# A change to a kernel

A Trainium2 kernel in raw Bass. Each change is traced through the code before it is run; then its result is given, and at the end why.

## The inputs

From the reference program:

~~~python
kernel_name = 'mk_vit_tower_cls_d4_tok_img1024_r4_820176'
~~~

The reference program's inputs, by name, type and shape:

~~~text
x: float32 [32, 3, 128, 128]
cls_tok: float32 [1, 1, 256]
L0_tok_W: float32 [256, 768]
L0_tok_b: float32 [256]
L0_attn_w_qkv: float32 [3072, 256]
L0_attn_w_proj: float32 [256, 1024]
L0_attn_b_proj: float32 [256]
L0_ffn_w1: float32 [256, 1024]
L0_ffn_b1: float32 [1024]
L0_ffn_w2: float32 [1024, 256]
L0_ffn_b2: float32 [256]
L1_attn_ln_gamma: float32 [256]
L1_attn_ln_beta: float32 [256]
L1_attn_w_qkv: float32 [3072, 256]
L1_attn_w_out: float32 [256, 1024]
L1_attn_b_out: float32 [256]
L1_ffn_Wg: float32 [256, 8]
L1_ffn_W1: float32 [8, 256, 512]
L1_ffn_W2: float32 [8, 256, 512]
L1_ffn_W3: float32 [8, 512, 256]
L2_attn_w_disp: float32 [256, 256]
L2_attn_b_disp: float32 [256]
L2_attn_w_val: float32 [256, 256]
L2_attn_b_val: float32 [256]
L2_attn_rel_pos_emb: float32 [32, 16]
L2_attn_w_state: float32 [16, 16]
L2_attn_b_state: float32 [16]
L2_attn_w_strain: float32 [16, 16]
L2_attn_b_strain: float32 [16]
L2_attn_w_state_i: float32 [16, 16]
L2_attn_w_state_j: float32 [16, 16]
L2_attn_w_pos: float32 [16, 16]
L2_attn_w_bond_out: float32 [16, 1]
L2_attn_b_bond_out: float32 [1]
L2_attn_w_damage: float32 [16, 16]
L2_attn_b_damage: float32 [16]
L2_attn_w_damage_out: float32 [16, 1]
L2_attn_b_damage_out: float32 [1]
L2_attn_w_cproj: float32 [256, 256]
L2_attn_b_cproj: float32 [256]
L2_ffn_wg: float32 [256, 16]
L2_ffn_bg: float32 [16]
L2_ffn_w1: float32 [16, 256, 64]
L2_ffn_b1: float32 [16, 64]
L2_ffn_w2: float32 [16, 64, 256]
L2_ffn_b2: float32 [16, 256]
L2_ffn_gamma: float32 [256]
L2_ffn_beta: float32 [256]
L3_attn_W_attn: float32 [256, 768]
L3_attn_b_attn: float32 [768]
L3_attn_W_proj: float32 [256, 256]
L3_attn_b_proj: float32 [256]
L3_ffn_Wg: float32 [256, 8]
L3_ffn_bg: float32 [8]
L3_ffn_W1: float32 [8, 256, 256]
L3_ffn_b1: float32 [8, 256]
L3_ffn_W2: float32 [8, 256, 256]
L3_ffn_b2: float32 [8, 256]
~~~

## The kernel

This version passes the check below. Parts that the changes do not touch are left out, as marked.

~~~python
import concourse.bass as bass
from concourse import mybir
from contextlib import ExitStack
f32 = mybir.dt.float32
bf16 = mybir.dt.bfloat16
ACT = mybir.ActivationFunctionType
ALU = mybir.AluOpType
AX = mybir.AxisListType
B, NPATCH, S, D = 32, 64, 65, 256
T = B * S
KC = D // 128
GS = 4
GT = GS * S
NG = B // GS
FT = 416
NF = T // FT
# ... lines 17 to 35 left out
    return ap.rearrange("p a b -> p (a b)")
def steps(nc, k, st, n):
    g = st.enter_context(nc.Fori(0, n))
# ... lines 39 to 53 stand in the diff
            @block.sync
            def _(sp):
                loads(sp)
        @block.tensor
        def _(pe):
            def mean(t):
                if t >= 2:
                    pe.wait_ge(k.centred, t - 1)
                for c in range(KC):
                    mm = nc.tensor.matmul(sums[t % 2][:, 0:FT], k.MEAN[:, :], src[:, c, cols[t]],
# ... lines 64 to 93 stand in the diff
                    for c in range(KC):
                        nc.scalar.activation(dst[:, c, cols[t]], dst[:, c, cols[t]], ACT.Identity,
                                             scale=affine[:, c:c + 1],
                                             bias=affine[:, KC + c:KC + c + 1]).then_inc(k.shifted, 1)
# ... lines 98 to 120 stand in the diff
    with ExitStack() as st:
        P = st.enter_context(nc.sbuf_tensor("patches", [128, 6, B * NPATCH], f32))
        WT = st.enter_context(nc.sbuf_tensor("tok_w", [128, 6, D], f32))
        block = st.enter_context(nc.Block())
# ... lines 125 to 127 left out
        def _(sp):
# ... lines 129 to 134 left out
            for dst, src in k.small_loads:
                sp.dma_start(dst, src).then_inc(k.small, 16)
# ... lines 137 to 139 left out
        def _(pool):
            nc.gpsimd.memset(k.MEAN[:, :], 1.0 / D).then_inc(k.consts, 1)
            nc.gpsimd.memset(k.ONES[:, :], 1.0).then_inc(k.consts, 1)
# ... lines 143 to 159 left out
        def _(act):
            act.wait_ge(k.tok_w, 48)
            for g in range(NG):
                for m in range(KC):
                    n = g * KC + m
                    act.wait_ge(k.filled, n + 1)
                    nc.scalar.activation(Hs[:, m, g * GS:(g + 1) * GS, 1:S],
                                         k.ps[n % 4][:, 0:G].rearrange("p (b s) -> p b s", s=NPATCH),
                                         ACT.Identity, bias=k.TOKB[:, m:m + 1]).then_inc(k.evicted, 1)
        @block.vector
        def _(dve):
            dve.wait_ge(k.tok_w, 48)
            for m in range(KC):
                nc.vector.tensor_copy(Hs[:, m, :, 0], k.CLS[:, m:m + 1].to_broadcast([128, B])).then_inc(k.centred, 1)
    nc.all_engine_barrier(sems_to_clear=k.step_sems)
HALF_TILES = 8 + GS
SLOT_TILES = [range(0, 3), range(3, 6), range(6, 8), range(8, 10), range(10, 12), range(12, 14), range(14, 16),
              range(16, 18), range(18, 20), range(20, 22), range(22, 24)]
NU = 2 * GS
def qkv_tile(t):
    half, r = 1 - t // HALF_TILES, t % HALF_TILES
    if r < 8:
        return half, (r // 4) * 8 + 4 * half + r % 4, None
    return half, None, r - 8
# ... lines 184 to 199 left out
def attention_fixed_point(nc, k):
    W = 2 * GT
    wsem, wcount = k.attn_loaded[0]
    with ExitStack() as st:
        def sb(name, shape, dt=f32):
            return st.enter_context(nc.sbuf_tensor(name, shape, dt))
        X = [sb("a0_x", [128, KC, GT]), sb("a0_x_next", [128, KC, GT])]
        QK = sb("a0_qk", [128, 16, GT])
        V = sb("a0_v", [S, GS, INNER])
# ... lines 209 to 240 left out
        def move(dve, i, t):
            _, n, w = qkv_place(QK, V, t)
            dve.wait_ge(k.signed, i + 1)
            nc.vector.scalar_tensor_tensor(C[0:n, i % 4, 0:w], SG[0:n, i % 4, 0:w], -HALF, C[0:n, i % 4, 0:w],
                                           ALU.mult, ALU.add).then_inc(k.moved, 1)
        def rounds(dve, i, t):
            dst, n, w = qkv_place(QK, V, t)
            dve.wait_ge(k.moved, i + 1)
            nc.vector.tensor_scalar(dst, C[0:n, i % 4, 0:w], MAGIC, -MAGIC, ALU.add, ALU.add).then_inc(k.rounded, 1)
# ... lines 250 to 280 left out
        def step(g, block, more):
# ... lines 282 to 348 left out
            def _(act):
                for u in range(NU + 3):
# ... lines 351 to 364 left out
                    if 1 <= u <= NU:
                        v = u - 1
                        act.wait_ge(k.summed, v + 1)
                        if v >= 1:
                            act.wait_ge(k.inverted, v)
                        nc.scalar.activation(LD[:, :].rearrange("p (r c) -> p r c", r=2), Sc[v % 2][0:S, :, 0:GT],
                                             ACT.Ln).then_inc(k.logged, 1)
                    if u < NU:
                        act.wait_ge(k.score_done, u + 1)
                        if u >= 2:
                            act.wait_ge(k.multiplied, u - 1)
                            act.wait_ge(k.summed, u - 1)
                        nc.scalar.activation(E[:, u % 2], SC[:, u % 2], ACT.Exp, scale=1.0 / QK8).then_inc(k.exped, 1)
                    if 1 <= u <= NU:
                        act.wait_ge(k.logged, v + 1)
                        if v >= 2:
                            act.wait_ge(k.multiplied, v - 1)
                        nc.scalar.activation(RD[:, v % 2], LD[:, :], ACT.Exp, scale=-1.0).then_inc(k.inverted, 1)
# ... lines 383 to 390 left out
            def _(dve):
# ... lines 392 to 399 left out
                for u in range(NU + 3):
# ... lines 401 to 414 left out
                    if 2 <= u <= NU + 1:
                        v = u - 2
                        pr = PR[:, v % 2]
                        dve.wait_ge(k.inverted, v + 1)
                        if v >= 2:
                            dve.wait_ge(k.weighted, v - 1)
                        nc.vector.tensor_tensor(pr, E[:, v % 2], RD[:, v % 2], ALU.mult).then_inc(k.multiplied, 1)
# ... lines 422 to 426 left out
                    if 2 <= u <= NU + 1:
                        dve.wait_ge(k.multiplied, v + 1)
# ... lines 429 to 436 left out
                    if u >= 3:
# ... lines 438 to 440 left out
                        nc.vector.scalar_tensor_tensor(CO[:, :], SO[:, :], -HALF, CO[:, :], ALU.mult,
# ... lines 442 to 449 left out
                for m in range(KC):
# ... lines 451 to 454 left out
                    nc.vector.scalar_tensor_tensor(C[:, m, 0:GT], SG[:, m, 0:GT], -HALF, C[:, m, 0:GT], ALU.mult,
# ... lines 456 to 466 left out
def ffn_piecewise(nc, k):
    NH = 8
    wsem, wcount = k.ffn0_loaded
    with ExitStack() as st:
        def sb(name, shape):
            return st.enter_context(nc.sbuf_tensor(name, shape, f32))
        SH = sb("f0_shifted", [128, 2, FT])
        XQ = sb("f0_rounded", [128, 2, FT])
        XS = sb("f0_left", [128, 2, FT])
# ... lines 476 to 480 left out
        g, block = steps(nc, k, st, NF)
# ... lines 482 to 500 left out
        def _(act):
            for m in range(NH):
                act.wait_ge(k.floored, m + 1)
# ... lines 504 to 506 left out
                nc.scalar.activation(Y0[:, m % 2], XS[:, m % 2], ACT.Gelu).then_inc(k.gelu0, 1)
                nc.scalar.activation(Y1[:, m % 2], XS[:, m % 2], ACT.Gelu, bias=k.EPS[:, 1:2]).then_inc(k.gelu1, 1)
        @block.gpsimd
        def _(pool):
            for m in range(NH):
                pool.wait_ge(k.gelu0, m + 1)
                pool.wait_ge(k.gelu1, m + 1)
                if m >= 2:
                    pool.wait_ge(k.multiplied, m - 1)
                nc.gpsimd.tensor_tensor(DY[:, m % 2], Y1[:, m % 2], Y0[:, m % 2], ALU.subtract).then_inc(k.subtracted, 1)
        @block.vector
        def _(dve):
            def segment(m):
# ... lines 520 to 523 left out
                                        ALU.add).then_inc(k.evicted, 1)
                dve.wait_ge(k.evicted, m + 1)
                nc.vector.tensor_scalar(XQ[:, m % 2], SH[:, m % 2], -FMAGIC, None, ALU.add).then_inc(k.quantised, 1)
                nc.vector.tensor_scalar(SH[:, m % 2], SH[:, m % 2], -FMAGIC, -SFLOOR, ALU.add, ALU.add).then_inc(k.moved, 1)
                dve.wait_ge(k.moved, m + 1)
                nc.vector.tensor_scalar(XS[:, m % 2], SH[:, m % 2], SMAGIC, -SMAGIC, ALU.add, ALU.add).then_inc(k.floored, 1)
                dve.wait_ge(k.quantised, m + 1)
                dve.wait_ge(k.floored, m + 1)
                nc.vector.tensor_tensor(XQ[:, m % 2], XQ[:, m % 2], XS[:, m % 2], ALU.subtract).then_inc(k.offset, 1)
            def interpolate(m):
                dve.wait_ge(k.subtracted, m + 1)
                dve.wait_ge(k.offset, m + 1)
                nc.vector.scalar_tensor_tensor(DY[:, m % 2], XQ[:, m % 2], 4.0, DY[:, m % 2], ALU.mult,
                                               ALU.mult).then_inc(k.multiplied, 1)
                dve.wait_ge(k.multiplied, m + 1)
# ... lines 539 to 553 left out
def attention_softmax(nc, k):
    W = 2 * GT
    wsem, wcount = k.attn_loaded[1]
    with ExitStack() as st:
        def sb(name, shape, dt=f32):
            return st.enter_context(nc.sbuf_tensor(name, shape, dt))
        X = [sb("a1_x", [128, KC, GT]), sb("a1_x_next", [128, KC, GT])]
        QK = sb("a1_qk", [128, 16, GT])
        V = sb("a1_v", [S, GS, INNER])
# ... lines 563 to 574 left out
        def evict(act, i, t):
            dst, n, w = qkv_place(QK, V, t)
            act.wait_ge(k.filled, i + 1)
            nc.scalar.activation(dst, lin[i % 3][0:n, 0:w], ACT.Copy).then_inc(k.evicted, 1)
# ... lines 579 to 594 left out
        def step(g, block, more):
            Hg = k.H[:, :, bass.ds(g * GT, GT)]
            slots = SLOT_TILES if more else SLOT_TILES[:5] + [range(0)] * 6
# ... lines 598 to 603 left out
            def _(pe):
# ... lines 605 to 611 left out
                for u in range(NU + 3):
                    todo = list(slots[u])
                    if u < NU:
# ... lines 615 to 617 left out
                        if u >= 2:
                            pe.wait_ge(k.copied, u - 1)
# ... lines 620 to 636 left out
                    if 2 <= u <= NU + 1:
                        v = u - 2
                        h, s = v // GS, v % GS
                        pe.wait_ge(k.copied, v + 1)
# ... lines 641 to 653 left out
                pe.wait_ge(k.copied, NU)
# ... lines 655 to 663 left out
            def _(act):
# ... lines 665 to 671 left out
                for u in range(NU + 3):
                    todo = list(slots[u])
                    if u >= 3:
# ... lines 675 to 677 left out
                        nc.scalar.activation(OT[:, 4 * h:4 * h + 4, s * S:(s + 1) * S],
                                             PV[:, 0:GT].rearrange("p (j c) -> p j c", j=4), ACT.Copy).then_inc(k.out_done, 1)
# ... lines 680 to 683 left out
                    if 1 <= u <= NU:
# ... lines 685 to 688 left out
                        nc.scalar.activation(PT[:, v % 2].rearrange("p (r c) -> p r c", r=2), Sc[v % 2][0:S, :, 0:GT],
                                             ACT.Copy).then_inc(k.copied, 1)
                    qkv(todo[1:])
            @block.vector
            def _(dve):
                nc.vector.tensor_copy(X[0][:, :, :], k.XN[:, :, bass.ds(g * GT, GT)]).then_inc(k.xg, 1)
                for u in range(NU + 1):
                    if u < NU:
# ... lines 697 to 707 left out
                        nc.vector.tensor_tensor(sm, sm, MX[:, u % 2].unsqueeze(2).to_broadcast([S, 8, S]),
                                                ALU.subtract).then_inc(k.centred, 1)
# ... lines 710 to 712 left out
                        nc.vector.reciprocal(SUM[:, u % 2], SUM[:, u % 2]).then_inc(k.inverted, 1)
                        dve.wait_ge(k.inverted, u + 1)
                        nc.vector.tensor_tensor(sm, sm, SUM[:, u % 2].unsqueeze(2).to_broadcast([S, 8, S]),
                                                ALU.mult).then_inc(k.probs, 1)
# ... lines 717 to 726 left out
def gates(nc, k, kind, E, WG, bias, store):
# ... lines 728 to 730 left out
    with ExitStack() as st:
        def sb(name, shape):
            return st.enter_context(nc.sbuf_tensor(f"{name}_{k.gates}", shape, f32))
# ... lines 734 to 750 left out
        def _(pe):
            pe.wait_ge(k.gate_w, 16 * k.gate_loads)
# ... lines 753 to 770 left out
        def _(dve):
# ... lines 772 to 794 left out
            if kind == "top2":
# ... lines 796 to 798 left out
                nc.vector.tensor_tensor(M2[:, :], M2[:, :], M1[:, :], ALU.subtract).then_inc(k.centred, 1)
# ... lines 800 to 806 left out
            else:
                link(nc.vector.reduce_max(M1[:, :], L[:, :, :], AX.X))
                nc.vector.tensor_tensor(L[:, :, :], L[:, :, :], per_expert(M1[:, :]), ALU.subtract).then_inc(k.centred, 1)
# ... lines 810 to 862 left out
def experts(nc, k, kind, E, store, weights, WIDTH, NF1):
# ... lines 864 to 866 left out
    with ExitStack() as st:
        def sb(name, shape):
            return st.enter_context(nc.sbuf_tensor(f"{name}_{k.mixtures}", shape, f32))
# ... lines 870 to 948 left out
        def _(dve):
            for n in range(2 * NF + 1):
                if PAIR and n < 2 * NF:
                    if n >= 2:
                        dve.wait_ge(k.projected, n - 1)
                    for q in range(NF1):
                        j = n * NF1 + q
                        dve.wait_ge(k.signed, j + 1)
                        nc.vector.tensor_tensor(HID[:, n % 2, q, :], SU[:, j % 2], k.ps[2 * (j % 3) + 1][:, 0:FT],
                                                ALU.mult).then_inc(k.hidden, 1)
                if n >= 1:
# ... lines 960 to 967 left out
                    for m in range(KC):
                        if PAIR:
                            nc.vector.tensor_tensor(TY[:, m], k.ps[6 + m][:, 0:FT], gate, ALU.mult).then_inc(k.gated, 1)
                        else:
                            b = 4 * D + KC + m
                            nc.vector.scalar_tensor_tensor(TY[:, m], k.ps[6 + m][:, 0:FT], W[x][:, b:b + 1], gate,
                                                           ALU.add, ALU.mult).then_inc(k.gated, 1)
# ... lines 975 to 978 left out
def windows(nc, k, skewed):
# ... lines 980 to 983 left out
    with ExitStack() as st:
        def sb(name, shape, dt=f32):
            return st.enter_context(nc.sbuf_tensor(name, shape, dt))
# ... lines 987 to 1001 left out
        def cols(bank):
# ... lines 1003 to 1005 left out
        def front_load(act, g):
            nc.scalar.activation(XG[:, :, :], k.XN[:, :, bass.ds(g * GT, GT)], ACT.Copy).then_inc(k.xg, 1)
# ... lines 1008 to 1014 left out
        def state_product(pe):
            pe.wait_ge(k.centred, 1)
            for m in range(KC):
                nc.tensor.matmul(cols(k.ps[m]), STATE, rows(MD, m), start=True, stop=True).then_inc(k.filled, 1)
        def inner_products(pe, m):
# ... lines 1020 to 1026 left out
            nc.tensor.matmul(cols(bank[0]), WJ, rows(ST, m), start=False, stop=True).then_inc(k.filled, 1)
            nc.tensor.matmul(cols(bank[1]), NSTRAIN, disp, start=True, stop=False)
            nc.tensor.matmul(cols(bank[1]), WI, rows(ST, m), start=False, stop=True).then_inc(k.filled, 1)
            if m == 1:
                pe.wait_ge(k.evicted, 2 * KC + 4)
            nc.tensor.matmul(cols(bank[2]), WDAM, disp, start=True, stop=True).then_inc(k.filled, 1)
# ... lines 1033 to 1037 left out
        def evict_state(act):
            for m in range(KC):
                act.wait_ge(k.filled, KC + m + 1)
                nc.scalar.activation(rows(ST, m), cols(k.ps[m]), ACT.Identity, bias=k.A2B[:, 2:3]).then_inc(k.evicted, 1)
        def evict_inner(act, g, m):
# ... lines 1043 to 1045 left out
            nc.scalar.activation(rows(AS, m), cols(bank[0]), ACT.Identity).then_inc(k.evicted, 1)
            act.wait_ge(k.filled, 2 * KC + 3 * m + 2)
            nc.scalar.activation(rows(BS, m), cols(bank[1]), ACT.Identity, bias=k.A2B[:, 3:4]).then_inc(k.evicted, 1)
            act.wait_ge(k.filled, 2 * KC + 3 * m + 3)
            nc.scalar.activation(rows(AD, m), cols(bank[2]), ACT.Identity).then_inc(k.evicted, 1)
            nc.scalar.activation(rows(BD, m), cols(bank[2]), ACT.Identity, scale=-1.0, bias=k.A2B[:, 4:5]).then_inc(k.evicted, 1)
        def window_stage(dve, n):
# ... lines 1053 to 1062 left out
            elif n == 5:
                nc.vector.tensor_tensor(MD[:, :, :], src[:, :, LAGS - 1:PAD],
                                        k.INVC[:, :].unsqueeze(1).to_broadcast([128, R, S]), ALU.mult).then_inc(k.moved, 1)
            else:
                nc.vector.tensor_tensor(MD[:, :, :], MD[:, :, :], DP[:, :, LAGS - 1:PAD], ALU.subtract).then_inc(k.centred, 1)
# ... lines 1068 to 1076 left out
        def centre(dve, s):
# ... lines 1078 to 1085 left out
            nc.vector.tensor_tensor(WS[:, s], WS[:, s], MX[:, s].unsqueeze(1).to_broadcast([S, LAGS, HEADS]),
                                    ALU.subtract).then_inc(k.shifted, 1)
# ... lines 1088 to 1090 left out
        def normaliser(dve, g):
# ... lines 1092 to 1095 left out
            nc.vector.reciprocal(total, total).then_inc(k.inverted, 1)
# ... lines 1097 to 1126 left out
        with ExitStack() as loop:
# ... lines 1128 to 1141 left out
            def _(pe):
# ... lines 1143 to 1149 left out
                for j in range(LAGS // 4):
# ... lines 1151 to 1158 left out
                    for m in range(KC):
                        for kind in range(2):
                            for q in range(4):
                                lag, slot = LAG[4 * j + q], (4 * j + q) % SLOTS
                                rows32 = slice(32 * (3 - q), 32 * (4 - q))
                                mm = nc.tensor.matmul(cols(k.ps[4 * half + 2 * kind + m])[rows32, :, lag:S],
# ... lines 1165 to 1179 left out
            def sigmoid(act, half):
                for m in range(KC):
                    n = half * KC + m
                    act.wait_ge(k.bonded, 4 * half + 4)
                    if n >= 1:
                        act.wait_ge(k.multiplied, n)
# ... lines 1186 to 1188 left out
            def _(act):
                for n, lag in enumerate(LAG):
                    inner = U[:, n % SLOTS].rearrange("p a r s -> p (a r) s")[:, :, 0:S - lag]
                    act.wait_ge(k.added, n + 1)
                    if n % 4 == 3:
                        act.wait_ge(k.offset, n // 4 + 1)
# ... lines 1195 to 1210 left out
            def _(dve):
                def combine(half):
                    if half == 0:
                        dve.wait_ge(k.transposed, GS)
                    for m in range(KC):
# ... lines 1216 to 1219 left out
                        nc.vector.scalar_tensor_tensor(lg, SIG[:, :], -10.0, k.ps[4 * half + m][:, 0:GT], ALU.mult,
                                                       ALU.add).then_inc(k.multiplied, 1)
                        dve.wait_ge(k.multiplied, n + 1)
                        nc.vector.tensor_scalar(lg, lg, k.A2B[:, 6:7], None, ALU.add).then_inc(k.combined, 1)
                AS, BS, AD, BD = (of_group(ap, g) for ap in (ASs, BSs, ADs, BDs))
                for n, lag in enumerate(LAG):
                    w = S - lag
                    if n >= SLOTS:
                        dve.wait_ge(k.bonded, n // 4 - 2)
                    nc.vector.scalar_tensor_tensor(U[:, n % SLOTS, 0, :, 0:w], AS[:, :, 0:w], k.POS[:, lag:lag + 1],
                                                   BS[:, :, lag:S], ALU.add, ALU.add).then_inc(k.added, 1)
# ... lines 1231 to 1243 stand in the diff
            def _(sp):
                sp.wait_ge(k.zeroed, 16 * NG)
                store(sp, before)
# ... lines 1247 to 1266 left out
        mm = nc.tensor.matmul(out[r:r + 32, :], V32[:, s, 8 * c + h, :], PT[:, h * S:(h + 1) * S],
                              start=(h % 2 == 0), stop=(h % 2 == 1))
    return mm
def windows_out(nc, k, skewed):
# ... lines 1271 to 1273 left out
    with ExitStack() as st:
        def sb(name, shape, dt=f32):
            return st.enter_context(nc.sbuf_tensor(name, shape, dt))
# ... lines 1277 to 1301 left out
        def _(pe):
# ... lines 1303 to 1310 left out
            for n in range(NB + 1):
                if n < NB:
                    s, c = n // 2, n % 2
                    if c == 0:
                        pe.wait_ge(k.multiplied, s + 1)
                    if n >= 2:
                        pe.wait_ge(k.copied, n - 1)
# ... lines 1318 to 1322 left out
                if n >= 1:
                    v = n - 1
                    s, c = v // 2, v % 2
                    pe.wait_ge(k.copied, v + 1)
# ... lines 1327 to 1338 left out
        def _(act):
            for n in range(NB):
# ... lines 1341 to 1343 left out
                nc.scalar.activation(PT[:, n % 2].rearrange("p (r c) -> p r c", r=2), Tr[n % 2][0:S, :, 0:GT],
                                     ACT.Copy).then_inc(k.copied, 1)
        @block.vector
        def _(dve):
            def pairs(ap):
                return ap.rearrange("p (a e w) -> p a e w", e=2, w=DH3)
            def normalise(s):
                wd = WD[:, s, :].rearrange("p (c h) -> p c h", h=HEADS)
                dve.wait_ge(k.arrived[s], 16)
                nc.vector.tensor_tensor(wd, wd, k.RSUM[:, bass.ds(g * GS + s, 1), :].to_broadcast([S, S, HEADS]),
                                        ALU.mult).then_inc(k.multiplied, 1)
# ... lines 1355 to 1371 left out
def small_tables(nc, k):
    with nc.Block() as block:
# ... lines 1374 to 1378 left out
        def _(act):
            act.wait_ge(k.a2_w, 16 * k.a2_loads)
            act.wait_ge(k.filled, 1)
            nc.scalar.activation(k.POS[:, :], k.ps[0][:, 0:LAGS], ACT.Copy).then_inc(k.evicted, 1)
            nc.scalar.mul(k.A2W["nstrain"], k.A2W["strain"], -1.0).then_inc(k.evicted, 1)
            act.wait_ge(k.evicted, 2)
        @block.vector
        def _(dve):
            dve.wait_ge(k.gate_w, 16 * k.gate_loads)
            nc.vector.memset(k.ZEROB[:, :], 0.0).then_inc(k.copied, 1)
            nc.vector.tensor_copy(k.EXB[:, :], k.EX[:, :]).then_inc(k.copied, 1)
    nc.all_engine_barrier(sems_to_clear=k.step_sems)
def ffn_slots(nc, k, store):
    NH = 8
    with ExitStack() as st:
        def sb(name, shape, dt=f32):
            return st.enter_context(nc.sbuf_tensor(name, shape, dt))
# ... lines 1396 to 1406 left out
                nc.vector.tensor_copy(SELB[:, :], SEL[:, :]).then_inc(k.selected, 1)
        g, block = steps(nc, k, st, NF)
        cols = bass.ds(g * FT, FT)
        @block.tensor
        def _(pe):
            pe.wait_ge(k.a2f_w, 32)
            for m in range(NH):
                if m >= 3:
                    pe.wait_ge(k.gelu0, m - 2)
                    pe.wait_ge(k.hidden, m - 2)
                for c in range(KC):
                    nc.tensor.matmul(k.ps[m % 3][:, 0:FT], k.F2W1[:, c, m * 128:(m + 1) * 128], k.XN[:, c, cols],
                                     start=(c == 0), stop=(c == KC - 1))
                nc.tensor.matmul(k.ps[3 + m % 3][:, 0:FT], k.EXB[:, m * 128:(m + 1) * 128], SELB[:, cols],
                                 start=True, stop=True).then_inc(k.filled, 1)
            for m in range(KC):
                nc.tensor.matmul(k.ps[6 + m][:, 0:FT], k.F2B2[:, m * 128:(m + 1) * 128], SEL[:, cols], start=True, stop=False)
# ... lines 1424 to 1437 left out
        def _(dve):
            for m in range(NH):
                dve.wait_ge(k.gelu0, m + 1)
                nc.vector.tensor_tensor(HID[:, m, :], GL[:, m % 2], k.ps[3 + m % 3][:, 0:FT], ALU.mult).then_inc(k.hidden, 1)
            dve.wait_ge(k.projected, 1)
            for m in range(KC):
                x = k.XN[:, m, cols]
# ... lines 1445 to 1454 left out
def attention_narrow(nc, k):
    NU = KC * GS
    W = 2 * GT
    with ExitStack() as st:
        def sb(name, shape, dt=f32):
            return st.enter_context(nc.sbuf_tensor(name, shape, dt))
        X = [sb("a3_x_next", [128, KC, GT]), sb("a3_x", [128, KC, GT])]
        QK = sb("a3_qk", [128, 4, GT])
# ... lines 1463 to 1502 left out
        with nc.Block() as block:
# ... lines 1504 to 1508 left out
            def _(pe):
                pe.wait_ge(k.a3_w, 32)
# ... lines 1511 to 1522 left out
        def step(g, block, more):
# ... lines 1524 to 1526 left out
            def _(pool):
                for u in range(NU):
# ... lines 1529 to 1533 left out
                    nc.gpsimd.tensor_tensor(KX[:, u % 2], QK[:, 2 + c, s * S:(s + 1) * S].unsqueeze(1).to_broadcast([128, 8, S]),
                                            k.HEADM[:, :].unsqueeze(2).to_broadcast([128, 8, S]), ALU.mult).then_inc(k.spread, 1)
            @block.tensor
            def _(pe):
                for u in range(NU + 3):
                    if u < NU:
                        c, s = u // GS, u % GS
                        pe.wait_ge(k.spread, u + 1)
# ... lines 1542 to 1550 left out
                    if u >= 3:
                        v = u - 3
                        c, s = v // GS, v % GS
                        pe.wait_ge(k.copied, v + 1)
# ... lines 1555 to 1567 left out
                    if 2 <= u <= NU + 1:
                        v = u - 2
                        pe.wait_ge(k.probs, v + 1)
                        if v >= 1:
                            pe.wait_ge(k.copied, v)
# ... lines 1573 to 1584 left out
            def _(act):
                nc.scalar.activation(X[1][:, :, :], k.XN[:, :, bass.ds(g * GT, GT)], ACT.Copy).then_inc(k.xg, 1)
                if more:
                    nc.scalar.activation(X[0][:, :, :], k.XN[:, :, bass.ds((g + 1) * GT, GT)], ACT.Copy).then_inc(k.xg, 1)
                for u in range(NU + 3):
                    if u >= 3:
# ... lines 1591 to 1593 left out
                        nc.scalar.activation(OT[:, c, s * S:(s + 1) * S], PV[:, 0:S], ACT.Copy).then_inc(k.out_moved, 1)
# ... lines 1595 to 1599 left out
                    if first <= u < first + 2:
                        if u == first:
                            act.wait_ge(k.scored, GS)
                            act.wait_ge(k.spread, GS)
                        evict(act, 3 + u - first, u - first, 0)
                    if 2 <= u <= NU + 1:
# ... lines 1606 to 1609 left out
                        nc.scalar.activation(PT[:, v % 2].rearrange("p (r c) -> p r c", r=2), Tr[0:S, :, 0:GT],
                                             ACT.Copy).then_inc(k.copied, 1)
            @block.vector
            def _(dve):
                def centre(u):
# ... lines 1615 to 1618 left out
                    nc.vector.tensor_tensor(SM[:, u % 3].rearrange("p (r j c) -> p r j c", r=2, c=S),
                                            Sc[u % 2][0:S, :, 0:GT].rearrange("p r (j c) -> p r j c", c=S),
                                            k.MASK[:, :].unsqueeze(1).unsqueeze(1).to_broadcast([S, 2, 4, S]),
# ... lines 1622 to 1625 left out
                    nc.vector.tensor_tensor(sm, sm, MX[:, u % 3].unsqueeze(2).to_broadcast([S, 8, S]),
                                            ALU.subtract).then_inc(k.centred, 1)
                def normalise(v):
# ... lines 1629 to 1632 left out
                    nc.vector.reciprocal(SUM[:, v % 3], SUM[:, v % 3]).then_inc(k.inverted, 1)
                    dve.wait_ge(k.inverted, v + 1)
                    nc.vector.tensor_tensor(sm, sm, SUM[:, v % 3].unsqueeze(2).to_broadcast([S, 8, S]),
                                            ALU.mult).then_inc(k.probs, 1)
# ... lines 1637 to 1656 left out
def write_out(nc, k, out):
    with nc.Block() as block:
        @block.sync
        def _(sp):
            sp.dma_start(out.rearrange("k p n -> p k n"), k.H[:, :, :]).then_inc(k.stored, 16)
            if k.dev:
                sp.wait_ge(k.gate_w, 16 * k.gate_loads); sp.wait_ge(k.a2_w, 16 * k.a2_loads); sp.wait_ge(k.zeroed, 16 * NG)
                if k.dev > 4: sp.wait_ge(k.a2f_w, 32); sp.wait_ge(k.a3_w, 32)
            sp.wait_ge(k.stored, k.stores + 16)
STEP_SEMS = ("filled evicted logged summed centred squared varied rooted inverted normed shifted xg "
             "moved rounded scored exped probs out_moved weighted out_done projected signed clipped "
             "score_signed score_moved score_done out_signed score_clipped multiplied prob_moved "
             "out_clipped biased added floored gelu0 gelu1 subtracted quantised offset masked maxed "
             "rowsum transposed copied gated hidden loaded prefetched padded bonded "
             "spread values arrived0 arrived1 arrived2 arrived3 routed combined").split()
def tower(nc, d, out, last=9):
    ctx = ExitStack()
    with ctx:
        k = Ctx()
        k.d = d
        k.dev = last + 1 if last < 8 else 0
        k.gates = k.mixtures = k.stores = k.first_loads = 0
        k.norms = 0
        def sb(name, shape, dt=f32):
            return ctx.enter_context(nc.sbuf_tensor(name, shape, dt))
# ... lines 1682 to 1685 left out
        k.WA = sb("weights_a", [128, 8192])
        k.WB = sb("weights_b", [128, 6144])
        k.WQKV = k.WA[:, 0:6144].rearrange("p (k n) -> p k n", k=KC)
        k.WPROJ = k.WA[:, 6144:8192].rearrange("p (k n) -> p k n", k=8)
        k.F0W1 = k.WB[:, 0:2048].rearrange("p (k n) -> p k n", k=KC)
        k.F0W2 = k.WB[:, 2048:4096].rearrange("p (k n) -> p k n", k=8)
        k.MEAN = sb("mean_weights", [128, 128])
        k.ONES = sb("ones", [128, 128])
        k.EPS = sb("small_constants", [128, 2])
        k.TOKB = sb("tok_bias", [128, KC])
        k.CLS = sb("class_token", [128, KC])
        k.A0B = sb("attn0_bias", [128, KC])
        k.F0B = sb("ffn0_bias", [128, 8 + KC])
        k.A1LN = sb("attn1_gamma_beta", [128, 2 * KC])
# ... lines 1700 to 1705 left out
        k.BG2, k.BG3 = sb("router_bias_2", [S, 16]), sb("router_bias_3", [S, 8])
        k.RANKS = sb("expert_ranks", [S, 16])
        k.LATER = sb("later_positions", [128, S])
        k.TB = TRI_BLOCK
        k.TRI = sb("earlier_in_block", [128, k.TB * k.TB])
        k.EX, k.EXB = sb("expert_rows", [16, 1024]), sb("expert_rows_bf16", [16, 1024], bf16)
        A2 = {"disp": [128, KC, D], "val": [128, KC, D], "proj": [128, KC, D]}
        A2.update({n: [128, 128] for n in ("strain", "nstrain", "wj", "wi", "wdam", "state")})
        k.A2W = {n: sb(f"attn2_{n}", shape)[tuple(slice(None) for _ in shape)] for n, shape in A2.items()}
        k.A2B = sb("attn2_biases", [128, 9])
        k.A2VB = sb("attn2_value_bias", [S, D])
        k.LOGW = sb("attn2_logit_weights", [128, 2, 56])
# ... lines 1718 to 1723 left out
        k.F2W1 = k.WA[:, 0:2048].rearrange("p (k n) -> p k n", k=KC)
        k.F2W2 = k.WA[:, 2048:4096].rearrange("p (k n) -> p k n", k=8)
        k.F2B1, k.F2B2 = sb("ffn2_b1", [128, 8]), sb("ffn2_b2", [16, D])
        k.F2LN = sb("ffn2_gamma_beta", [128, 2 * KC])
        k.A3W = k.WA[:, 4096:5632].rearrange("p (k n) -> p k n", k=KC)
        k.A3P = k.WA[:, 5632:6144].rearrange("p (k n) -> p k n", k=KC)
        k.A3B, k.A3VB = sb("attn3_biases", [128, 6]), sb("attn3_value_bias", [S, D])
        k.HEADM = sb("head_of_channel", [128, 8])
        k.gate_list = [(k.WG1[:, :, :], "wg1"), (k.WG2[:, :, :], "wg2"), (k.WG3[:, :, :], "wg3"), (k.BG2[:, :], "bg2"),
                       (k.BG3[:, :], "bg3"), (k.RANKS[:, :], "ranks"), (k.LATER[:, :], "later"), (k.TRI[:, :], "tri"), (k.EX[:, :], "ex"),
                       (k.F2B1[:, :], "f2b1"), (k.F2B2[:, :], "f2b2"), (k.F2LN[:, :], "f2ln"), (k.A3B[:, :], "a3b"),
                       (k.A3VB[:, :], "a3vb"), (k.HEADM[:, :], "headm")]
        k.a2_list = [(k.A2W[n], "a2" + n) for n in A2 if n != "nstrain"]
        k.a2_list += [(k.A2B[:, :], "a2b"), (k.A2VB[:, :], "a2vb"), (k.LOGW[:, :, :], "logw"), (k.REL[:, :], "rel"),
                      (k.WPOS[:, :], "wpos"), (k.INVC[:, :], "invc"), (k.LMASK[:, :], "lmask")]
        k.gate_loads, k.a2_loads = len(k.gate_list), len(k.a2_list)
        k.PS = ctx.enter_context(nc.psum_tensor("banks", [128, 8, 512], f32))
        k.ps = [k.PS[:, i] for i in range(8)]
        (k.filled, k.evicted, k.logged, k.summed, k.centred, k.squared, k.varied, k.rooted, k.inverted,
         k.normed, k.shifted, k.xg, k.moved, k.rounded, k.scored, k.exped, k.probs, k.out_moved, k.weighted,
         k.out_done, k.projected, k.signed, k.clipped, k.score_signed, k.score_moved, k.score_done,
         k.out_signed, k.score_clipped, k.multiplied, k.prob_moved, k.out_clipped, k.biased, k.added,
         k.floored, k.gelu0, k.gelu1, k.subtracted, k.quantised, k.offset, k.masked, k.maxed, k.rowsum,
         k.transposed, k.copied, k.gated, k.hidden, k.loaded, k.prefetched, k.padded, k.bonded,
         k.spread, k.values, k.arrived0, k.arrived1, k.arrived2, k.arrived3, k.routed,
# ... lines 1749 to 1758 left out
        k.gate_w, k.a2_w, k.a2f_w, k.a3_w = (sem(n) for n in ("router_loaded", "attn2_loaded", "ffn2_loaded", "attn3_loaded"))
# ... lines 1760 to 1764 left out
        def load_tables(sp):
            for dst, n in k.gate_list:
                sp.dma_start(dst, d[n]).then_inc(k.gate_w, 16)
        def load_attn1(sp):
            load_attn(sp, 1)
            for dst, n in k.a2_list:
                sp.dma_start(dst, d[n]).then_inc(k.a2_w, 16)
            for b in range(0, B, GS):
                sp.dma_start(skewed[b:b + GS].rearrange("b (t c) -> t b c", c=(S + LAGS) * HEADS),
                             k.ZEROS[:, :].unsqueeze(1).to_broadcast([S, GS, (S + LAGS) * HEADS])).then_inc(k.zeroed, 16)
        def load_late(sp):
            sp.dma_start(k.F2W1, d["f2w1"].rearrange("k p n -> p k n")).then_inc(k.a2f_w, 16)
            sp.dma_start(k.F2W2, d["f2w2"].rearrange("k p n -> p k n")).then_inc(k.a2f_w, 16)
            sp.dma_start(k.A3W, d["a3w"].rearrange("k p n -> p k n")).then_inc(k.a3_w, 16)
            sp.dma_start(k.A3P, d["a3p"].rearrange("k p n -> p k n")).then_inc(k.a3_w, 16)
        def load_attn(sp, i):
            sp.dma_start(k.WQKV, d[f"attn{i}_wqkv"].rearrange("k p n -> p k n")).then_inc(k.attn_w, 16)
            sp.dma_start(k.WPROJ, d[f"attn{i}_wproj"].rearrange("k p n -> p k n")).then_inc(k.attn_w, 16)
# ... lines 1783 to 1816 left out
        if last >= 8:
            layernorm(nc, k, k.H, k.XN)
            gates(nc, k, "top1", 8, k.WG3, k.BG3[:, :], gate3)
            experts(nc, k, "gelu", 8, gate3, d["experts3"], 4 * D + 2 * KC, 2)
        write_out(nc, k, out)
def laid_out(x):
# ... lines 1823 to 1857 left out
    a["bg2"], a["bg3"] = rows(x["L2_ffn_bg"]), rows(x["L3_ffn_bg"])
    a["ranks"] = rows(16 - np.arange(16)).astype(f)
    a["later"] = rows(S - 1 - np.arange(S), 128).astype(f)
    a["ex"] = (np.arange(16)[:, None] == np.arange(1024)[None, :] // 64).astype(f)
# ... lines 1862 to 1917 left out
~~~

## The check

Each version is built for the chip and then run in the instruction-level simulator with its race detector on. The run must end, and the outputs must be finite and agree with the reference within bounds. A version can fail by a data race, a semaphore race, a deadlock, NaN or inf, wrong values, a read of memory that it has not written, or a refusal by the build. The simulator fills memory that was never written with NaN and refuses most reads of bytes that still belong to an earlier tile.

## Change 1, to the kernel above

~~~diff
--- before.py
+++ after.py
@@ -39,15 +39,17 @@
     st.callback(nc.all_engine_barrier, sems_to_clear=k.step_sems)
     return g, st.enter_context(nc.Block())
 def layernorm(nc, k, src, dst, affine=None, loads=None):
-    sums, variance = k.ps[0:2], k.ps[2:4]
+    sums, variance, spread = k.ps[0:2], k.ps[2:4], k.ps[4:6]
+    Q = FT // 4
     k.norms += 1
     with ExitStack() as st:
         def sb(name, shape):
             return st.enter_context(nc.sbuf_tensor(f"{name}_{k.norms}", shape, f32))
         XC = sb("ln_centred", [128, NF, KC, FT])
         SQ = sb("ln_squares", [128, 2, KC, FT])
-        SD = sb("ln_std", [128, 2, FT])
-        RS = sb("ln_rstd", [128, 2, FT])
+        SD = sb("ln_std", [128, 2, Q])
+        RS = sb("ln_rstd_folded", [128, 2, Q])
+        RB = sb("ln_rstd", [128, 2, FT])
         block = st.enter_context(nc.Block())
         cols = [slice(t * FT, (t + 1) * FT) for t in range(NF)]
         if loads:
@@ -64,30 +66,48 @@
                                           start=(c == 0), stop=(c == KC - 1))
                 mm.then_inc(k.summed, 1)
             mean(0)
-            for t in range(NF):
+            for t in range(NF + 1):
                 if t + 1 < NF:
                     mean(t + 1)
-                pe.wait_ge(k.squared, t + 1)
-                if t >= 2:
-                    pe.wait_ge(k.rooted, t - 1)
-                for c in range(KC):
-                    mm = nc.tensor.matmul(variance[t % 2][:, 0:FT], k.MEAN[:, :], SQ[:, t % 2, c, :],
-                                          start=(c == 0), stop=(c == KC - 1))
-                mm.then_inc(k.varied, 1)
+                if t < NF:
+                    pe.wait_ge(k.squared, t + 1)
+                    if t >= 2:
+                        pe.wait_ge(k.rooted, t - 1)
+                    for c in range(KC):
+                        for b in range(4):
+                            mm = nc.tensor.matmul(variance[t % 2][32 * b:32 * b + 32, 0:Q], k.MEAN[:, 0:32],
+                                                  SQ[:, t % 2, c, b * Q:(b + 1) * Q], start=(c == 0), stop=(c == KC - 1))
+                    mm.then_inc(k.varied, 1)
+                if t >= 1:
+                    u = t - 1
+                    pe.wait_ge(k.inverted, u + 1)
+                    if u >= 2:
+                        pe.wait_ge(k.copied, u - 1)
+                    for b in range(4):
+                        mm = nc.tensor.matmul(spread[u % 2][:, b * Q:(b + 1) * Q], k.ONES[32 * b:32 * b + 1, :],
+                                              RS[32 * b:32 * b + 1, u % 2, :], start=True, stop=True)
+                    mm.then_inc(k.spread, 1)
         @block.scalar
         def _(act):
-            for t in range(NF + 1):
+            for t in range(NF + 2):
                 if t < NF:
                     act.wait_ge(k.centred, t + 1)
                     if t >= 2:
                         act.wait_ge(k.varied, t - 1)
                     nc.scalar.activation(SQ[:, t % 2], XC[:, t], ACT.Square).then_inc(k.squared, 1)
-                if t >= 1:
-                    act.wait_ge(k.varied, t)
-                    if t >= 3:
-                        act.wait_ge(k.inverted, t - 2)
-                    nc.scalar.activation(SD[:, (t - 1) % 2], variance[(t - 1) % 2][:, 0:FT], ACT.Sqrt,
+                if 1 <= t <= NF:
+                    u = t - 1
+                    act.wait_ge(k.varied, u + 1)
+                    if u >= 2:
+                        act.wait_ge(k.inverted, u - 1)
+                    nc.scalar.activation(SD[:, u % 2], variance[u % 2][:, 0:Q], ACT.Sqrt,
                                          bias=k.EPS[:, 0:1]).then_inc(k.rooted, 1)
+                if t >= 2:
+                    u = t - 2
+                    act.wait_ge(k.spread, u + 1)
+                    if u >= 2:
+                        act.wait_ge(k.normed, u - 1)
+                    nc.scalar.activation(RB[:, u % 2], spread[u % 2][:, 0:FT], ACT.Copy).then_inc(k.copied, 1)
             if affine:
                 for t in range(NF):
                     act.wait_ge(k.normed, t + 1)
@@ -98,23 +118,23 @@
         @block.gpsimd
         def _(pool):
             for t in range(NF):
-                pool.wait_ge(k.inverted, t + 1)
+                pool.wait_ge(k.copied, t + 1)
                 nc.gpsimd.tensor_tensor(dst[:, :, cols[t]], XC[:, t],
-                                        RS[:, t % 2].unsqueeze(1).to_broadcast([128, KC, FT]),
+                                        RB[:, t % 2].unsqueeze(1).to_broadcast([128, KC, FT]),
                                         ALU.mult).then_inc(k.normed, 1)
         @block.vector
         def _(dve):
-            for t in range(NF + 2):
+            for t in range(NF + 1):
                 if t < NF:
                     dve.wait_ge(k.summed, t + 1)
                     nc.vector.tensor_tensor(XC[:, t], src[:, :, cols[t]],
                                             sums[t % 2][:, 0:FT].unsqueeze(1).to_broadcast([128, KC, FT]),
                                             ALU.subtract).then_inc(k.centred, 1)
-                if t >= 2:
-                    u = t - 2
+                if t >= 1:
+                    u = t - 1
                     dve.wait_ge(k.rooted, u + 1)
                     if u >= 2:
-                        dve.wait_ge(k.normed, u - 1)
+                        dve.wait_ge(k.spread, u - 1)
                     nc.vector.reciprocal(RS[:, u % 2], SD[:, u % 2]).then_inc(k.inverted, 1)
     nc.all_engine_barrier(sems_to_clear=k.step_sems)
 def tokens(nc, k):
@@ -1231,13 +1251,13 @@
                     if n % 4 == 3:
                         nc.vector.tensor_tensor(U[:, n % SLOTS, 1, :, 0:w], AD[:, :, 0:w], BD[:, :, lag:S],
                                                 ALU.add).then_inc(k.offset, 1)
-                    if n % 3 == 3 - 1 and n // 3 < GS:
+                    if n % 3 == 2 and n // 3 < GS:
                         centre(dve, n // 3)
-                    if 14 <= n < 14 + 7:
+                    if 14 <= n < 21:
                         window_stage(dve, n - 14)
-                    if n == 19 + 2:
+                    if n == 21:
                         combine(0)
-                    if n == 19 + 4:
+                    if n == 23:
                         normaliser(dve, before)
                 combine(1)
             @block.sync
~~~

### Trace

1. The diff by hunk.
- Header: adds `spread` = banks 4 and 5, and `Q = FT // 4`. T = 2080, FT = 416, NF = 5, Q = 104. `SD` and `RS` shrink to [128, 2, 104]; new `RB` is [128, 2, 416].
- Tensor block: variance goes to four 32-partition slices of banks 2 and 3. A new group of four matmuls writes banks 4 and 5 and increments `k.spread`. The loop runs t = 0..5.
- Scalar block: the Sqrt covers Q columns. A new copy from `spread` to `RB` increments `k.copied`. The loop runs t = 0..6.
- Pool block: waits `k.copied` and reads `RB`.
- Vector block: the reciprocal moves one trip earlier, and its reuse wait changes from `k.normed` to `k.spread`.
- Windows: constants only: 3 - 1 = 2, 14 + 7 = 21, 19 + 2 = 21, 19 + 4 = 23. Nothing changes there.

2. Variance shapes. `k.MEAN[:, 0:32]` is [128, 32] and `SQ[:, t % 2, c, b * Q:(b + 1) * Q]` is [128, 104]. Each output is therefore [32, 104], at partitions 0, 32, 64 and 96. The columns tile 0..415 exactly. Each row of quadrant b holds the channel mean of squares for tokens 104b..104b+103. Both operands are SBUF fp32, and the column tiles begin at 32j, which is legal.

3. Do the interleaved accumulation groups erase one another? The order is c = 0 for b = 0..3 with start, then c = 1 for b = 0..3 without. The Trainium skill's PSUM page limits the clearing to bank × written quadrants, and each b owns one quadrant. When c = 1 arrives, its bits are set by its own c = 0, so it adds. All 128 partitions of columns 0..103 are written before Sqrt reads them. Different column tiles may use one bank at the same time. This closes.

4. Spread values. The operands are `k.ONES[32 * b:32 * b + 1, :]`, [1, 128], and `RS[32 * b:32 * b + 1, u % 2, :]`, [1, 104]. The output is [128, 104] at columns 104b..104b+103. The largest column is 415, inside the 512-column bank. The product is 1.0 × rstd, so every partition gets the value for its token. Each of the four has `start=True`, and later ones clear bits of the same bank, but bits are not data and nothing accumulates afterwards. The values close.

5. First reads. `ONES` is filled by `nc.gpsimd.memset(k.ONES[:, :], 1.0)` in the token phase, which ends with `nc.all_engine_barrier`. `RS` is written on all 128 partitions by the reciprocal, and PE waits `k.inverted, u + 1`. `RB` is written by the copy, and Pool waits `k.copied, t + 1`. Pool touches only SBUF. This closes.

6. Slot reuse with u = 2, slot 0.
- `SD`: ACT waits `inverted >= 1`, so the reciprocal of 0 has read it.
- `RS`: DVE waits `spread >= 1`, so the matmuls of 0 have read it.
- Spread bank 4: PE waits `copied >= 1`, so the copy of 0 is out.
- `RB`: ACT waits `normed >= 1`, so Pool has finished 0.
- Variance bank 2 at t = 2: PE waits `rooted >= 1`.
- `SQ` at t = 2: ACT waits `varied >= 1`; that increment sits on the last of eight matmuls, and the skill has matmuls complete in program order.

For u = 4 the same waits ask for 3 each, which is the release of u = 2. The moved `normed` wait is replaced correctly, since Pool no longer reads `RS`.

7. Does the new loop stop?
- At t = 0 PE issues mean 0, mean 1 and variance 0.
- At t = 1 it issues mean 2 (centred 1), variance 1 (squared 2), then spread 0 (inverted 1). ACT trip 1 does square 1 and root 0; DVE trip 1 then inverts 0.
- At middle trip t = 3, PE does mean 4, variance 3 (squared 4, rooted 2), spread 2 (inverted 3, copied 1). Copy 0 comes in ACT trip 2 and needs only spread 0.
- ACT trip 3 does square 3, whose centred 4 needs mean 3, issued in PE trip 2 ahead of spread 1.
- At t = 5 PE does only spread 4, needing inverted 5 and copied 3. Copy 2 is in ACT trip 4 and needs spread 3 counts and normed 1. Copy 4 follows in ACT trip 6, and Pool ends at copied 5.

There is no cycle. DVE now ends at t = 5 with u = 4, so all five reciprocals occur.

8. Semaphores. `spread` and `copied` stand in `STEP_SEMS`. Within layernorm each has one incrementing engine, and the closing barrier clears `k.step_sems`. `small_tables` also increments `copied` but ends in the same clearing barrier. No semaphore race appears.

9. Space. Before, `SD` and `RS` took 2 × 3328 = 6656 bytes per partition. After, 832 + 832 + 3328 = 4992. It shrinks.

10. Engines against one another on banks. Banks 4 and 5 are written by PE and read by ACT under waits. Banks 2 and 3 are between PE and ACT under `varied` and `rooted`. Banks 0 and 1 keep `summed` and `centred`. These close, which leaves PE against itself.

11. Do the four spread matmuls collide? Their contraction rows sit at partitions 0, 32, 64 and 96, so each uses its own row group of the array. The TensorE page states that matmuls in distinct row groups run concurrently, starting about 4 ns apart. All four write `spread[u % 2][:, ...]`, all four quadrants of one bank. Only the columns differ, and within the group nothing stands between them; the waits come before b = 0. The PSUM page warns that different row tiles may not access one bank at the same time, that software must synchronise them, and that such writes raise the collision error at 4 or more fp32 columns. Here there are 104.

12. Does completion order save it? The page's in-order start and end says the last finishes last, not that the first ends before the second begins. Overlap within the bank remains. In step 2 the variance matmuls used column tiles of full 128-row contraction, the permitted case; this group is the forbidden one. Disjoint columns do not help, because the rule is by bank.

13. Every layernorm reaches this at u = 0, right after the first reciprocal. Values, slots and counts are otherwise sound. The one fault found is unordered writes by four row tiles into bank 4, then bank 5. It is expected to be reported as a PSUM bank conflict, if the detector models row tiles within TensorE. Should it treat the PE queue as fully ordered, nothing else found would stop the version.

Verdict before the run: it fails with a data race (chance of passing: 42 in 100).

### Result

The version failed with a data race.

~~~text
PsumBankConflict: PSUM bank conflict (core 0): PE WRITE(banks) and the earlier PE WRITE(banks) both use PSUM bank 4, partitions 0-31, and nothing orders them: the earlier instruction is PE instruction #119 and engine PE is only synchronized with PE instructions through #108. PSUM collision: two Tensor Engine matmuls from different row tiles (stationary operands at SBUF partitions 0 and 32, tiling mode 32x128) write the same PSUM bank quadrant (partitions 0-127 and 0-127) without ordering. The PE array runs different row tiles of one tiling mode concurrently; on trn2 this is NRT error 1004 (PSUM_COLLISION) at 4 or more fp32 columns per matmul and silently wrong sums at 1-2 columns.
Prior Instruction I-314 :  PE Matmult wait:S[inverted]>=1 out=[dt.float32@banks_set+2048:[[4096, 128], [1, 104]]] in=[dt.float32@ln_rstd_folded_1_set:[[208, 1], [1, 104]], dt.float32@ones_set:[[128, 1], [1, 128]]] start_tensor_calc=True stop_tensor_calc=True tile_size=(32, 128) tile_position=(0, 0) 
Current Instruction I-315 :  PE Matmult out=[dt.float32@banks_set+2152:[[4096, 128], [1, 104]]] in=[dt.float32@ln_rstd_folded_1_set+6656:[[208, 1], [1, 104]], dt.float32@ones_set+4096:[[128, 1], [1, 128]]] start_tensor_calc=True stop_tensor_calc=True tile_size=(32, 128) tile_position=(32, 0) 
~~~

## Trying a fix

Step 11 found it. Instructions I-314 and I-315, with `ONES` and `RS` rows at partitions 0 and 32, write bank 4 at byte offsets 2048 and 2152 in elements, 104 columns apart. Giving each row tile its own bank, 4 to 7, removes every shared bank and keeps the folding.

~~~diff
--- before.py
+++ after.py
@@ -40,6 +40,7 @@
     return g, st.enter_context(nc.Block())
 def layernorm(nc, k, src, dst, affine=None, loads=None):
-    sums, variance, spread = k.ps[0:2], k.ps[2:4], k.ps[4:6]
+    sums, variance = k.ps[0:2], k.ps[2:4]
     Q = FT // 4
+    spread = k.PS[:, 4:8, 0:Q]
     k.norms += 1
     with ExitStack() as st:
@@ -82,8 +83,8 @@
                     u = t - 1
                     pe.wait_ge(k.inverted, u + 1)
-                    if u >= 2:
-                        pe.wait_ge(k.copied, u - 1)
+                    if u >= 1:
+                        pe.wait_ge(k.copied, u)
                     for b in range(4):
-                        mm = nc.tensor.matmul(spread[u % 2][:, b * Q:(b + 1) * Q], k.ONES[32 * b:32 * b + 1, :],
+                        mm = nc.tensor.matmul(spread[:, b, :], k.ONES[32 * b:32 * b + 1, :],
                                               RS[32 * b:32 * b + 1, u % 2, :], start=True, stop=True)
                     mm.then_inc(k.spread, 1)
@@ -108,5 +109,6 @@
                     if u >= 2:
                         act.wait_ge(k.normed, u - 1)
-                    nc.scalar.activation(RB[:, u % 2], spread[u % 2][:, 0:FT], ACT.Copy).then_inc(k.copied, 1)
+                    nc.scalar.activation(RB[:, u % 2].rearrange("p (b c) -> p b c", b=4), spread,
+                                         ACT.Copy).then_inc(k.copied, 1)
             if affine:
                 for t in range(NF):
~~~

Row tile b now writes only bank 4 + b, in every trip. The banks are single buffered, so PE waits `copied >= u` before spread u; copy u - 1 needs only spread u - 1, issued one PE trip earlier, so no cycle arises. Banks 6 and 7 are idle in `layernorm`. The remaining risks are the copy over four banks and a later fault in values or in the detector's view of the last matmul's increment. Chance of passing: 86 in 100.

The patched version passed the check.

The pass confirms that separate banks cure the fault. The patch gives up double buffering: spread u cannot overlap copy u - 1. It was not run on a chip. The tries' "byte offsets 2048 and 2152" are fp32 element offsets. "removes every shared bank" holds for row tiles only; variance column tiles still share one. Copy u - 1 does not need "only spread u - 1": from u = 3 it also waits `normed`.

## Why change 1 failed

The Trainium skill's PSUM page has the deciding rule: different row tiles must not access one PSUM bank at the same time, and software must order them. Before the change, both layernorm products contracted over all 128 partitions, so there were no separate row tiles. A chip would be harmed too: the page measured error 1004 at 4 or more fp32 columns for such writes, and these have 104.

The trace in hindsight. Step 11 decided it. Step 12 rightly refused to let in-order completion excuse the overlap, and step 3 correctly cleared the variance matmuls, whose 128-row contraction uses column tiles only. The result settles the doubt in step 13, "if the detector models row tiles within TensorE": it does. The failing run stopped at I-315, so it did not test the later trips of steps 6 to 8. The patched version ran to the end with the `RS`, `RB`, `SD`, `SQ` and variance waits unchanged; only the spread bank's `copied` wait differs.

To carry over. When a matmul is split into several with short contractions at partitions 0, 32, 64 and 96, check whether their outputs share a PSUM bank and quadrant. Disjoint columns and TensorE queue order do not make different row tiles safe there.
